# A change to a kernel

A Trainium2 kernel in raw Bass. Each change is traced through the code before it is run; then its result is given, and at the end why.

## The inputs

From the reference program:

~~~python
kernel_name = 'mk_adj_resnorm_d4_adj_r2_c228e2'
~~~

The reference program's inputs, by name, type and shape:

~~~text
x: float32 [4096, 64]
adj: int32 [4096, 4096]
L0_gnn_entity_embs: float32 [4096, 64]
L0_gnn_W: float32 [64, 64]
L0_gnn_a: float32 [128, 1]
L1_gnn_W: float32 [64, 64]
L1_gnn_a: float32 [128, 1]
L2_gnn_a: float32 [128, 1]
L3_gnn_a: float32 [128, 1]
~~~

## The kernel

This version passes the check below. Parts that the changes do not touch are left out, as marked.

~~~python
import math
from contextlib import ExitStack
import concourse.bass as bass
from concourse import mybir
ALU = mybir.AluOpType
ACT = mybir.ActivationFunctionType
AX = mybir.AxisListType
F32 = mybir.dt.float32
BF16 = mybir.dt.bfloat16
U8 = mybir.dt.uint8
I32 = mybir.dt.int32
U16 = mybir.dt.uint16
F8 = mybir.dt.float8e4
RMAX = bass.bass_isa.ReduceOp.max
P = 128
SLOPE = (0.2, 0.2, 0.01, 0.2)
ELU, NONE, RELU = "elu", "none", "relu"
OUTPUT = (ELU, ELU, NONE, RELU)
EPS = 1e-5
MAX_BOUND = 32.0
STEP = 270 / 16
KS = 32
LEVEL = 13.5
RANGE = 500.0
MAX_SQUARES = 1e8
GUARD = 39.75
TOP = 10.0
W_TOP = 60.0
LOW = 120.0
# ... lines 30 to 36 stand in the diff
NEGATIVE_AT = (6, 0)
TURN_FROM = (2, 0, -2)
EMPTY_AFTER = (3, 2, 0)
COUNT_AT = (5, 3, 1)
NONE_AT = (7, 7, 5)
BOTH_AT = (7, 7, 6)
NATURAL_AT = (1, 2)
ROWS_OUT_AT, ROWS_IN_AT = 4, 5
TERMS_AT, PRODUCTS_AT, EVACUATE_AT, SPLIT_AT = 24, 28, 29, 29
LAGS = (7,) * 10 + (6,) * 4 + (5,) * 14 + (6, 6, 7, 7)
LAST_LAGS = (7,) * 10 + (6,) * 4 + (5,) * 4 + (4,) * 14
LAG = 7
SUMS_AT, TURN_AT, TURNED_AT = 8, 10, 12
MAGIC = float(0x5F3759DF)
def build(nc, x, adj, ent, W0, a0, W1, a1, a2, a3, out):
    N, F = x.shape
    NB = N // P
    SB = 4
    NS = NB // SB
    CW = SB * P
    F1 = F + 1
    RING = 4
    URING = 8
    CHUNK = 2048
    NCH = N // CHUNK
    LAYERS = 4
    HALF = N // 2
    TR = 4
    MR = 4
    STEPS = 2 * (LAYERS - 1)
    HB = NB // 2
    NT = NB // SB
    ctx = ExitStack()
    with ctx:
        def sb(name, shape, dt):
            return ctx.enter_context(nc.sbuf_tensor(name, shape, dt))
        def ps(name):
            return ctx.enter_context(nc.psum_tensor(name, [P, 512], F32))
        def sem(name):
            return ctx.enter_context(nc.semaphore(name))
        h = [sb("h0", [P, NB, F1], F32), sb("h1", [P, NB, F1], F32)]
        agg = sb("agg", [P, NB, F1], F32)
        tmp = sb("tmp", [P, NB, F1], F32)
        identf = sb("identf", [P, P], F32)
        negb = sb("negb", [P, P], BF16)
        onesf = sb("onesf", [P, P], F32)
        picks = sb("picks", [65, P], BF16)
        wmat = sb("wmat", [F, 2, F], F32)
        acol = sb("acol", [F, LAYERS, 2], F32)
        arep = sb("arep", [F, 2 * LAYERS, P], F32)
        wt = sb("wt", [F, 2, F], F32)
        wrow = sb("wrow", [P, LAYERS, 2, F], F32)
        E = sb("E", [F1, 2, F1], F32)
        colsum = sb("colsum", [F1, P], F32)
        meanrow = sb("meanrow", [P, F1], F32)
        scol = sb("scol", [P, NB], F32)
        dcol = sb("dcol", [P, NB], F32)
        ycol = sb("ycol", [P, NB], F32)
        st = sb("st", [P, 8, NB], F32)
        ext = sb("ext", [P, 4], F32)
        exta = sb("exta", [P, 4], F32)
        drow = sb("drow", [P, N], F32)
        nat = sb("nat", [P, 2, SB, N], BF16)
        ring = sb("ring", [P, 4 * SB * CW], F32)
        rmax = sb("rmax", [P, SB, NCH], F32)
        sm = sb("sm", [P, 8, SB], F32)
        wsum = sb("wsum", [P, LAYERS, 2], F32)
        rT = sb("rT", [P, NB], F32)
        diag = sb("diag", [P, 4, SB, P], F32)
        stg = sb("stg", [P, 2, NB, CW], U8)
        numF = sb("numF", [P, 2 * CW], F32)
        bins = sb("bins", [P, CW], BF16)
        both = sb("both", [KS, CW], BF16)
        fold = sb("fold", [P, F], F32)
        foldb = sb("foldb", [P, KS], BF16)
        onesb = sb("onesb", [KS, P], BF16)
        pick4 = sb("pick4", [P, 1], F32)
        count_row = sb("count_row", [P, P], F32)
        lane = sb("lane", [P, 32], F32)
        base = sb("base", [P, 1], F32)
        ccol = sb("ccol", [P, NB], F32)
        warep = sb("warep", [F, P], F32)
        steps = sb("steps", [P, KS], F32)
        empty = sb("empty", [KS, NS], F32)
# ... lines 121 to 126 stand in the diff
        dless = sb("dless", [P, NB], F32)
        wcol = sb("wcol", [P, NB], F32)
        rcol = sb("rcol", [P, NB], F32)
        exps = ring[:, :].rearrange("p (r k i) -> p r k i", r=4, k=SB)
        U = ring[:, 0:4096].rearrange("p (r i) -> p r i", r=URING)
        junk = ring[:, 4096:5120].bitcast(BF16)
        xrow = ring[:, 5120:6144].rearrange("p (h i) -> p h i", h=2)
        s2hi = ring[0:65, 6144:6656].bitcast(BF16).rearrange("p (h i) -> p h i", h=2)
        s2r = ring[0:65, 6656:7168]
        s2mid = ring[0:65, 7168:7424].bitcast(BF16)
        s2rows = ring[0:65, 7424:7936].bitcast(BF16).rearrange("p (h i) -> p h i", h=2)
        numT = numF[0:F1, 0:CW]
        ent_t = ring[:, 4096:6144].rearrange("p (b f) -> p b f", f=F)
        x_t = ring[:, 6144:8192].rearrange("p (b f) -> p b f", f=F)
        xT = [diag[0:F, c].rearrange("p k j -> p (k j)") for c in range(SB)]
        VW = [nat[:, 1, k].bitcast(F32).rearrange("p (b f) -> p b f", f=F) for k in range(2)]
        MT = sb("MT", [F, 2 * F], F32)
        EF = sb("EF", [P, 2, F1], F32)
        T = nat[:, 0].rearrange("p k j -> p (k j)").bitcast(F32).rearrange("p (t i) -> p t i", t=TR)
        TP = ring[:, :].rearrange("p (t i) -> p t i", t=TR)
        VD = nat[:, 1, 2, 0:2048].bitcast(F32).rearrange("p (b f) -> p b f", f=32)
        IND = nat[:, 1, 2, 2048:2048 + NB * KS].rearrange("p (b k) -> p b k", k=KS)
        N16 = [nat[:, 0, k].rearrange("p (q j) -> p q j", j=NB) for k in range(SB)]
        N8 = [nat[:, 0, k].bitcast(U8).rearrange("p (q j) -> p q j", j=2 * NB)[:, :, 0:NB] for k in range(SB)]
        NW = [nat[:, 0, k].bitcast(F32).rearrange("p (q t) -> p t q", t=2 * NT) for k in range(SB)]
        M = [stg[:, m].rearrange("p b i -> p (b i)") for m in range(2)]
        MW = [M[m].bitcast(U16).rearrange("p (t i) -> p t i", t=NT) for m in range(2)]
        M8 = [M[m].bitcast(F8).rearrange("p (t i k) -> p t i k", t=NT, k=SB) for m in range(2)]
        mring = [M[u // 2][:, HALF * SB * (u % 2):HALF * SB * (u % 2 + 1)] for u in range(MR)]
        mtile = [mring[u].bitcast(F8).rearrange("p (i k) -> p i k", k=SB) for u in range(MR)]
        Wall = ctx.enter_context(nc.psum_tensor("Wall", [P, RING * 512], F32))
        Rall = ctx.enter_context(nc.psum_tensor("Rall", [P, 2 * 512], F32))
        Wp = [Wall[:, 512 * i:512 * i + 512] for i in range(RING)]
        rowp = [Rall[:, 512 * i:512 * i + 512] for i in range(2)]
        accp = [ps("accp0"), ps("accp1")]
        Qn = Rall[:, :].rearrange("p (c x) -> p c x", c=2)
        Qa = Rall[:, :].rearrange("p (b f) -> p b f", f=F)
        Qw = Rall[:, 0:2 * F].rearrange("p (t f) -> p t f", f=F)
        Qs = Rall[:, 512:640].rearrange("p (k b) -> p k b", b=HB)
        rowD = nc.dram_tensor("rowD", [N], F32, kind="Internal").ap()
        row_q = rowD.rearrange("(b q p) -> q b p", q=4, p=32)
        maskT = nc.dram_tensor("maskT", [P, NB * N], U8, kind="Internal").ap()
        loaded0 = sem("loaded0")
        loaded = sem("loaded")
        entities_loaded = sem("entities_loaded")
        x_loaded = sem("x_loaded")
        setup_pe = sem("setup_pe")
        setup_dve = sem("setup_dve")
        hready = sem("hready")
        out_ready = sem("out_ready")
        adj_v = adj.rearrange("(p b) j -> b p j", b=NB)
        nat_j = nat[:, :, :, :].rearrange("p h k (j b) -> p h k b j", b=NB)
        drow_b = drow[:, :].rearrange("p (j b) -> p b j", b=NB)
        x_v = x.rearrange("(p b) f -> p b f", b=NB)
        ent_v = ent.rearrange("(p b) f -> p b f", b=NB)
        out_v = out.rearrange("(p b) f -> p b f", b=NB)
        mask_v = maskT.rearrange("p (b i) -> p b i", b=NB)
        mask_t = maskT.rearrange("p (t i) -> p t i", t=NT)
        path = {n: sem(n) for n in (
            "diag_d", "drow_mm", "drow_ok", "cs_mm", "cs_ok", "mr_mm", "mr_ok",
            "binned", "diag_ok", "rows_mm", "rows_ev", "rows_ok", "turned", "saved", "stored0", "stored1",
            "w_full", "u_full", "p_full", "acc_full", "numt_ok", "nat_mm", "agg_ok")}
        L = [path | {n: sem(f"{n}_{l}") for n in (
            "ext_ready", "ext_all", "elu_in", "elu_out", "left", "go") + tuple(
                f"landed{i}" for i in range(2))} for l in range(LAYERS)]
        Z = {n: sem("z_" + n) for n in (
            "ext_ready", "ext_all", "squares", "squares_all", "zeroed", "w_ready", "lev_ready", "cols_ready",
            "values_ready", "ind_ready", "x_kept", "s_turned", "s_out", "s_rows", "warep_ok", "xt_mm", "xt_ok", "row_mm", "row_ok", "binned", "turned", "evacuated", "counted",
            "bins", "folded", "levels", "x_ok", "e_full", "t_used", "num_ok", "nat_mm", "agg_ok",
            "y_full", "stored0", "stored1", "adj0", "adj1", "adj2", "adj3", "left", "go", "x_again")}
        C = {n: sem(n) for n in (
            "choice", "recips", "summed", "scaled", "activated", "squared", "normed",
            "d_ready", "q_ready", "w_ready", "vw_ready", "s_ready", "r_ready", "r_turned", "r_out", "rows",
            "tiles", "ptiles", "p_max", "used", "lifted", "w_lifted", "q_free", "v_ready", "filled", "row_free", "num_ok", "turned_mm", "turned_ok", "half_out") + tuple(
# ... lines 201 to 208 left out
        DVE_B = tuple(b for b in range(NB) if b not in POOL_B)
        ND, NP = len(DVE_B), len(POOL_B)
        def made(g, b):
            return g * ND + sum(1 for m in DVE_B if m < b), g * NP + sum(1 for m in POOL_B if m < b)
        def number(d, blocks):
            return d // len(blocks) * NB + blocks[d % len(blocks)]
# ... lines 215 to 229 left out
        def _(sp):
# ... lines 231 to 251 left out
            def mask_load(n):
                g, t = n // NT, n % NT
                at = HALF * SB * (g % 2)
                sp.dma_start(mring[n % MR], mask_t[:, t, at:at + HALF * SB]).then_inc(C[f"mask{n % MR}"], 16)
            def out_rows(f):
                half = f % 2
                sp.wait_ge(C["r_turned"], f + 1)
                for q in range(4):
                    sp.dma_start(row_q[q, HB * half:HB * half + HB, :],
                                 rT[32 * q + HB * half:32 * q + HB * half + HB, :]).then_inc(C["r_out"], 16)
            def in_rows(f):
                i = slice(HALF * (f % 2), HALF * (f % 2) + HALF)
                sp.wait_ge(C["r_out"], 16 * 4 * (f + 1))
                sp.dma_start(drow[:, i], rowD[i].partition_broadcast(P)).then_inc(C["rows"], 16)
            def fast():
                sp.wait_ge(Z["stored1"], 16 * NS // 2)
                sp.wait_ge(Z["y_full"], NB * NS)
                for n in range(2, STEPS * NT):
                    if n >= MR:
                        d, q = made((n - MR) // NT, (n - MR) % NT * SB + SB)
# ... lines 272 to 274 left out
                    f = (n - MR) // NT + 1
                    if f < STEPS and n % NT == (MR + ROWS_OUT_AT) % NT and n >= MR:
                        out_rows(f)
                    if f < STEPS and n % NT == (MR + ROWS_IN_AT) % NT and n >= MR:
                        in_rows(f)
            def others():
                for u in range(2):
                    sp.wait_ge(C[f"mask{u}"], 16)
                sp.wait_ge(C["rows"], 16)
# ... lines 284 to 292 left out
            for s in range(NS):
                sp.wait_ge(Z["evacuated"], 2 * SB * (s + 1))
                sp.dma_start(mask_t[:, :, CW * SB * s:CW * SB * (s + 1)],
                             M[s % 2].rearrange("p (t i) -> p t i", t=NT)).then_inc(Z[f"stored{s % 2}"], 16)
                if s == 1:
# ... lines 298 to 300 left out
                    i = slice(2 * CW, N)
                    sp.wait_ge(Z["s_out"], 16 * 4)
                    sp.dma_start(drow[:, i], rowD[i].partition_broadcast(P)).then_inc(Z["s_rows"], 16)
            sp.wait_ge(Z["stored0"], 16 * NS // 2)
            sp.wait_ge(Z["stored1"], 16 * (NS // 2 - 1))
            sp.wait_ge(Z["y_full"], NB * (NS - 1))
            sp.wait_ge(Z["counted"], NS - 1)
            out_rows(0)
            in_rows(0)
            for n in range(2):
                mask_load(n)
            branch(sp, fast, others)
            for half in range(2):
                sp.wait_ge(C["half_out"], half + 1)
                b = slice(HB * half, HB * half + HB)
                sp.dma_start(out_v[:, b], h[dst(LAYERS - 1)][:, b, 0:F]).then_inc(out_ready, 16)
            sp.wait_ge(out_ready, 32)
        @block.gpsimd
        def _(pool):
            def adj_load(s, k):
                pool.dma_start(nat[:, 0, k, :], adj_v[s * SB + k]).then_inc(Z[f"adj{k}"], 16)
            nc.gpsimd.memset(VD[:, :, :], 0.0).then_inc(Z["zeroed"], 1)
            pool.wait_ge(loaded0, 32)
            adj_load(0, 0)
            pool.wait_ge(entities_loaded, 16)
            for k in range(1, SB):
                adj_load(0, k)
            def binarise0(s, k):
                pool.wait_ge(Z[f"adj{k}"], 16 * (s + 1))
                nc.gpsimd.tensor_scalar(N8[k], N16[k], MASK, 0.0, ALU.min, ALU.max).then_inc(Z["binned"], 1)
            def next_load(s, k):
                pool.wait_ge(Z["turned"], 2 * (SB * s + k + 1))
                adj_load(s + 1, k)
            def general(l):
                S = L[l]
                def load(s, half):
                    for k in range(SB):
                        pool.dma_start(nat[:, half, k, :], adj_v[s * SB + k]).then_inc(
                            S[f"landed{half}"], 16)
                load(0, 0)
                load(1, 1)
                with pool.Fori(1, NS // 2) as J:
                    pool.wait_ge(S["turned"], J * 2 * NB - NB)
                    load(J * 2, 0)
                    pool.wait_ge(S["turned"], J * 2 * NB)
                    load(J * 2 + 1, 1)
            def extremes(l):
                S = L[l]
                pool.wait_ge(S["ext_ready"], 1)
                nc.gpsimd.partition_all_reduce(exta[:, 0:2], ext[:, 0:2], P, RMAX).then_inc(S["ext_all"], 1)
            def others():
                for l in range(LAYERS):
                    extremes(l)
                    general(l)
                    pool.drain().then_inc(L[l]["left"], 1)
                    if l + 1 < LAYERS:
                        pool.wait_ge(L[l]["go"], 1)
                        pool.drain()
            pool.wait_ge(Z["ext_ready"], 1)
            nc.gpsimd.partition_all_reduce(exta[:, 0:2], ext[:, 0:2], P, RMAX).then_inc(Z["ext_all"], 1)
            pool.wait_ge(x_loaded, 16)
            nc.gpsimd.tensor_copy(h[0][:, :, 0:F], x_t).then_inc(Z["x_kept"], 1)
            pool.wait_ge(Z["squares"], 1)
            nc.gpsimd.partition_all_reduce(exta[:, 3:4], ext[:, 3:4], P, RMAX).then_inc(Z["squares_all"], 1)
            for k in range(SB):
                next_load(0, k)
            for s in range(1, NS):
                binarise0(s, 0)
                for k in range(1, SB):
                    binarise0(s, k)
                    if s + 1 < NS:
                        next_load(s, k - 1)
# ... lines 373 to 392 stand in the diff
                pool.wait_ge(C["p_max"], q + 1)
                nc.gpsimd.tensor_tensor(TP[:, q % TR, :], TP[:, q % TR, :], mtile[n % MR][:, :, b % SB],
# ... lines 395 to 405 stand in the diff
            pe.wait_ge(setup_dve, 1)
            pe.wait_ge(loaded0, 32)
            nc.tensor.matmul(Wp[3][0:F, 0:F], wmat[:, 0, :], identf[0:F, 0:F], start=True,
                             stop=True).then_inc(setup_pe, 1)
            pe.wait_ge(setup_dve, 2)
            nc.tensor.matmul(Wp[2][:, 0:F], arep[:, 1, :], wt[:, 0, :], start=True, stop=True).then_inc(setup_pe, 1)
            nc.tensor.matmul(Wp[3][0:F, P:2 * P], wt[:, 0, :], arep[:, 0, :], start=True, stop=True).then_inc(
                setup_pe, 1)
            def colsums(l):
                S = L[l]
                V = h[src(l)]
                e = E[:, 1 if l == 1 else 0, :]
                for b in range(NB):
                    mm = nc.tensor.matmul(accp[0][0:F1, 0:P], V[:, b, :], onesf[:, :], start=(b == 0), stop=(b == NB - 1))
                mm.then_inc(S["cs_mm"], 1)
                pe.wait_ge(S["cs_ok"], 1)
                nc.tensor.matmul(accp[0][:, 0:F1], colsum[:, :], e, start=True, stop=True).then_inc(S["mr_mm"], 1)
            def tile(g, b):
                values = VW[(1 + g // 2) % 2]
                if b % HB == 0:
                    pe.wait_ge(C["vw_ready"], (g // 2) * 2 + 1 + b // HB)
                d, q = made(g, b)
                if b in POOL_B:
                    pe.wait_ge(C["ptiles"], q + 1)
                    t = TP[:, q % TR, :]
                else:
                    pe.wait_ge(C["tiles"], d + 1)
                    t = T[:, d % TR, :]
                for c in range(SB):
                    a = F * (c % 2)
                    if b == 0 and g and a == 0:
                        pe.wait_ge(C["num_ok"], 2 * g - 1 + c // 2)
                    mm = nc.tensor.matmul(accp[c // 2][a:a + F, :], values[:, b, :],
                                          t[:, CW * c:CW * c + CW], start=(b == 0), stop=(b == NB - 1))
                mm.then_inc(C["used"], 1)
            def natural(g, p):
                e = 1 if 1 + g // 2 == 1 else 0
                if p == 0:
                    pe.wait_ge(C["num_ok"], 2 * g + 2)
                    pe.wait_ge(C["q_free"], g + 1)
                else:
                    pe.wait_ge(C["turned_ok"], 2 * g + 1)
                for c in range(2):
                    a = F * c
                    for k in range(SB):
                        at = CW * p + P * k
                        mm = nc.tensor.matmul(rowp[c][:, F1 * k:F1 * k + F1],
                                              numF[a:a + F, at:at + P], EF[a:a + F, e, :], start=True, stop=True)
                mm.then_inc(C["turned_mm"], 1)
            def fast():
                for g in range(STEPS):
                    for b in range(NB):
                        tile(g, b)
                        if g == 0 and b == 1:
                            natural0(NS - 1)
                        if g and b in NATURAL_AT:
                            natural(g - 1, NATURAL_AT.index(b))
                for p in range(2):
                    natural(STEPS - 1, p)
            def others():
                for l in range(LAYERS):
                    pe.wait_ge(hready, l + 1)
                    general(l)
                    pe.drain().then_inc(L[l]["left"], 1)
                    if l + 1 < LAYERS:
                        pe.wait_ge(L[l]["go"], 1)
                        pe.drain()
            def general(l):
                S = L[l]
                V = h[src(l)]
                e = E[:, 1 if l == 1 else 0, :]
# ... lines 477 to 608 left out
            def sums0(s, t):
                n = NT * s + t
# ... lines 611 to 618 left out
                for k in range(SB):
                    a = F * (k % 2)
                    nc.tensor.matmul(num[a:a + F, :], VW[0][:, SB * t + k, :], exps[:, n % 4, k, :],
                                     start=(t == 0 and k < 2), stop=(t == NT - 1 and k >= 2))
                for k in range(SB):
                    mm = nc.tensor.matmul(den[32 * k:32 * k + 32, :], VD[:, SB * t + k, :], exps[:, n % 4, k, :],
                                          start=(t == 0), stop=(t == NT - 1))
                mm.then_inc(Z["t_used"], 1)
            def natural0(s):
                pe.wait_ge(Z["num_ok"], 2 * s + 2)
                bank = sums_of(s)[0]
                for k in range(SB):
                    nc.tensor.matmul(bank[:, F1 * k:F1 * k + F], numF[:, P * k:P * k + P], fold[:, :],
                                     start=True, stop=True)
                    mm = nc.tensor.matmul(bank[:, F1 * k + F:F1 * k + F1], numF[:, CW + P * k:CW + P * k + P],
                                          pick4[:, :], start=True, stop=True)
                mm.then_inc(Z["nat_mm"], 1)
            def first():
                for c in range(2):
                    turn_x(c)
                for c in range(2):
                    s_row(c)
                for k in range(SB):
                    turn0(0, k)
                count(0)
                fold_bins(0)
                levels(0)
                turns = {NT * s + k + TURN_FROM[min(s, 2)]: (s + 1, k) for s in range(NS - 1) for k in range(SB)}
                for s in range(NS):
                    more, at = s + 1 < NS, COUNT_AT[min(s, 2)]
                    for t in range(NT):
                        if NT * s + t in turns:
                            turn0(*turns[NT * s + t])
                        sums0(s, t)
                        if s == 0 and t in (1, 5):
                            more_weights(t // 5)
                        if t == 2 and s:
                            natural0(s - 1)
                        if more and t == at:
                            count(s + 1)
                        if more and t == at + 1:
                            fold_bins(s + 1)
                        if more and t == at + 2:
                            levels(s + 1)
            first()
            pe.drain().then_inc(Z["left"], 1)
            branch(pe, fast, others)
        @block.scalar
        def _(act):
            for l, a in ((1, a1), (2, a2), (3, a3)):
                act.dma_start(acol[:, l, :], a.rearrange("(t f) o -> f (t o)", t=2),
                              allow_slow_non_contiguous=True).then_inc(loaded, 16)
            act.dma_start(wmat[:, 1, :], W1).then_inc(loaded, 16)
            def colsums(l):
                S = L[l]
                act.wait_ge(S["cs_mm"], 1)
                nc.scalar.activation(colsum[:, :], accp[0][0:F1, 0:P], ACT.Copy).then_inc(S["cs_ok"], 1)
                act.wait_ge(S["mr_mm"], 1)
                nc.scalar.activation(meanrow[:, :], accp[0][:, 0:F1], ACT.Copy).then_inc(S["mr_ok"], 1)
            def blocks(half, one):
                for b in range(HB * half, HB * half + HB):
                    one(slice(b, b + 1))
            def negative_exp():
                B = slice(0, HB)
                act.wait_ge(C["recips"], 1)
                nc.scalar.activation(tmp[:, B, 0:F], tmp[:, B, 0:F], ACT.Exp)
                act.drain().then_inc(C["activated"], 1)
            def fill(g):
                act.wait_ge(C["rows"], 16 * (g + 1))
                if g == 0:
                    act.wait_ge(Z["agg_ok"], NS - 1)
                for m in range(2):
                    if g and m == 0:
                        act.wait_ge(C["row_free"], g)
                    if g and m == 1:
                        act.wait_ge(C["tiles"], ND * g)
# ... lines 695 to 700 stand in the diff
                A, below = agg[:, B, 0:F], tmp[:, B, 0:F]
                if l:
                    g = f - 2
                    act.wait_ge(C["used"], NB * (g + 1))
                    for b in range(2):
                        nc.scalar.activation(numF[:, CW * b:CW * b + CW], accp[b][:, :],
# ... lines 707 to 715 stand in the diff
                    act.drain()
                    nc.scalar.activation(Qa, below, ACT.Exp, scale=-1.0)
# ... lines 718 to 723 stand in the diff
                blocks(half, lambda b: nc.scalar.activation(h[dst(l)][:, b, 0:F], agg[:, b, 0:F], ACT.Square,
                                                            bias=fst[:, 3, b], accum_out=fst[:, 4, b]))
                act.drain()
                nc.scalar.activation(fst[:, 6, B], fst[:, 4, B], ACT.Ln, scale=1.0 / F, bias=eps[:, 0:1])
                act.drain()
# ... lines 729 to 748 stand in the diff
                                                            scale=fst[:, 7, b], bias=fst[:, 8, b]))
            def column_weights(f):
                l, half = parts(f)
                B = slice(HB * half, HB * half + HB)
                slope = SLOPE[l + 1]
                act.wait_ge(C["d_ready"], f + 1)
                nc.scalar.activation(qcol[:, (l + 1) % 2, B], dless[:, B], ACT.Exp, scale=1.0 - slope).then_inc(
# ... lines 756 to 761 stand in the diff
                act.wait_ge(C["s_ready"], f + 1)
                nc.scalar.activation(rcol[:, B], scol[:, B], ACT.Exp, scale=SLOPE[l + 1] - 1.0)
                act.drain().then_inc(C["r_ready"], 1)
            def weights(f):
                column_weights(f)
                row_weights(f)
# ... lines 768 to 777 stand in the diff
                    act.drain().then_inc(L[l]["left"], 1)
                    exp_of_negative(l)
                    if l + 1 < LAYERS:
                        act.wait_ge(L[l]["go"], 1)
                        act.drain()
            def exp_of_negative(l):
                S = L[l]
                if OUTPUT[l] == ELU:
                    act.wait_ge(S["elu_in"], 1)
                    nc.scalar.activation(tmp[:, :, 0:F], tmp[:, :, 0:F], ACT.Exp).then_inc(S["elu_out"], 1)
            def general(l):
                S = L[l]
                for c in range(N // CW):
                    act.wait_ge(S["drow_mm"], c + 1)
                    nc.scalar.activation(drow_b[:, SB * c:SB * c + SB, :],
                                         rowp[c % 2][:, :].rearrange("p (b j) -> p b j", b=SB), ACT.Copy).then_inc(
                        S["drow_ok"], 1)
                colsums(l)
                def save(s, half, use, t):
                    if t == 0:
                        act.wait_ge(S[f"stored{half}"], use * 16 + 16)
                    act.wait_ge(S["turned"], s * NB + t + 1)
                    nc.scalar.activation(stg[:, half, t, :], Wp[t % RING][:, :], ACT.Relu,
                                         bias=1.0).then_inc(S["saved"], CW // NB)
                def exponential(s, b):
                    act.wait_ge(S["u_full"], s * NB + b + 1)
                    nc.scalar.activation(U[:, b % URING, :], U[:, b % URING, :], ACT.Exp,
                                         bias=dcol[:, b:b + 1]).then_inc(S["p_full"], 1)
                def evacuate_rows(s, half):
                    act.wait_ge(S["rows_mm"], 2 * s + 1)
                    nc.scalar.activation(s2hi[:, half, :], rowp[0][0:65, :], ACT.Copy).then_inc(S["rows_ev"], 1)
                    nc.scalar.activation(s2rows[0:1, half, :], rowp[0][0:1, :], ACT.Copy).then_inc(S["rows_ev"], 1)
                    act.wait_ge(S["rows_mm"], 2 * s + 2)
                    nc.scalar.activation(xrow[:, half, :], rowp[1][:, :], ACT.Copy).then_inc(S["rows_ev"], 1)
                def sums(s, half):
                    act.wait_ge(S["acc_full"], s + 1)
                    nc.scalar.activation(numT[:, :], accp[half][0:F1, :], ACT.Copy).then_inc(S["numt_ok"], 1)
                def turned_sums(s, bank):
                    act.wait_ge(S["nat_mm"], s + 1)
                    nc.scalar.activation(agg[:, bass.ts(s, SB), :],
                                         bank[:, 0:SB * F1].rearrange("p (k f) -> p k f", k=SB),
                                         ACT.Copy).then_inc(S["agg_ok"], 1)
                def super_block(s, half, use, first=False, last=False):
                    for t in range(2, NB):
                        save(s, half, use, t)
                        exponential(s, t - 2)
                        if t == SUMS_AT and not first:
                            sums(s - 1, 1 - half)
                        if t == TURNED_AT and not first:
                            turned_sums(s - 1, rowp[0])
                        if t == EVACUATE_AT and not last:
                            evacuate_rows(s + 1, 1 - half)
                    for t in range(2):
                        if not last:
                            save(s + 1, 1 - half, use + (1 if half else 0), t)
                        exponential(s, NB - 2 + t)
                evacuate_rows(0, 0)
                for t in range(2):
                    save(0, 0, 0, t)
                super_block(0, 0, 0, first=True)
                with act.Fori(0, NS // 2 - 1) as J:
                    super_block(J * 2 + 1, 1, J)
                    super_block(J * 2 + 2, 0, J + 1)
                super_block(NS - 1, 1, NS // 2 - 1, last=True)
                sums(NS - 1, 1)
                turned_sums(NS - 1, accp[0])
            def x_out(c):
                act.wait_ge(Z["xt_mm"], c + 1)
                nc.scalar.activation(xT[c % SB], Wp[c % 2][0:F, :], ACT.Copy).then_inc(Z["xt_ok"], 1)
            def s_row(c):
                act.wait_ge(Z["row_mm"], c + 1)
                cs = slice(CW * c, CW * c + CW)
                nc.scalar.activation(drow[:, cs], accp[c][:, :], ACT.Identity, scale=1.0 - SLOPE[0],
                                     bias=lev[:, 1:2]).then_inc(Z["row_ok"], 1)
            def powers(s, t):
                n = NT * s + t
                for k in range(SB):
                    b = SB * t + k
                    act.wait_ge(Z["y_full"], SB * n + k + 1)
                    e = nc.scalar.activation(exps[:, n % 4, k, :], exps[:, n % 4, k, :], ACT.Exp,
                                             bias=ycol[:, b:b + 1]).then_inc(Z["e_full"], 1)
            def evacuate0(s, k):
# ... lines 860 to 862 left out
                for m in range(2):
                    act.wait_ge(Z["turned"], 2 * (SB * s + k) + m + 1)
                    nc.scalar.activation(MW[s % 2][:, SB * m:SB * m + SB, 2 * P * k:2 * P * k + 2 * P],
                                         rowp[m][:, :].bitcast(U16).rearrange("p (t i) -> p t i", t=SB),
                                         ACT.Copy, scale=float(ONE)).then_inc(Z["evacuated"], 1)
            def none_above(s):
                act.wait_ge(Z["counted"], s + 1)
                nc.scalar.activation(bins[:, :], accp[1][:, :], ACT.Exp, scale=-64.0).then_inc(Z["bins"], 1)
            def none_in_both(s):
                act.wait_ge(Z["folded"], s + 1)
                nc.scalar.activation(both[:, :], accp[1][0:KS, :], ACT.Exp, scale=100.0, bias=lev[0:KS, 0:1],
                                     accum_out=empty[:, s:s + 1]).then_inc(Z["bins"], 1)
            def sums_out(s):
                if s:
                    act.wait_ge(Z["nat_mm"], s)
                act.wait_ge(Z["t_used"], NT * (s + 1))
                for m in range(2):
                    nc.scalar.activation(numF[:, CW * m:CW * m + CW], sums_of(s)[m][:, :],
                                         ACT.Copy).then_inc(Z["num_ok"], 1)
            def natural_out(s):
                act.wait_ge(Z["nat_mm"], s + 1)
                nc.scalar.activation(agg[:, SB * s:SB * s + SB, :], sums_of(s)[0][:, 0:SB * F1].rearrange(
                    "p (k f) -> p k f", k=SB), ACT.Copy).then_inc(Z["agg_ok"], 1)
            def first():
                act.wait_ge(setup_pe, 3)
                nc.scalar.activation(warep[:, :], Wp[3][0:F, P:2 * P], ACT.Copy).then_inc(Z["warep_ok"], 1)
# ... lines 889 to 895 left out
                nc.scalar.activation(wcol[:, :], dcol[:, :], ACT.Exp, scale=SLOPE[0],
                                     bias=lev[:, 3:4]).then_inc(Z["w_ready"], 1)
# ... lines 898 to 904 left out
                for s in range(NS):
                    more, m = s + 1 < NS, min(s, 2)
                    for t in range(NT):
# ... lines 908 to 928 left out
        def _(dve):
# ... lines 930 to 1001 left out
            def constants():
# ... lines 1003 to 1012 left out
                v.tensor_scalar(qcol[:, 0, :], dcol[:, :], exta[:, 1:2], None, ALU.add)
# ... lines 1014 to 1052 left out
            def first_invert():
                B = slice(0, HB)
# ... lines 1055 to 1058 left out
                v.tensor_tensor(A, A, rows_of(fst[:, 0, B], HB), ALU.mult)
# ... lines 1060 to 1064 left out
            def first_add_up():
                B = slice(0, HB)
# ... lines 1067 to 1076 left out
            def invert(f, p):
                l, half = parts(f)
                if l == 0:
                    B = slice(HB, NB)
                    if p == 0:
# ... lines 1082 to 1085 left out
                        v.tensor_tensor(Qa, Qa, rows_of(fst[:, 0, B], HB), ALU.mult)
# ... lines 1087 to 1092 left out
                b = slice(HB * half + 2 * SB * p, HB * half + 2 * SB * p + 2 * SB)
# ... lines 1094 to 1103 left out
            def add_up(f):
                l, half = parts(f)
                B = slice(HB * half, HB * half + HB)
# ... lines 1107 to 1123 left out
            def scores(f):
                l, half = parts(f)
                B = slice(HB * half, HB * half + HB)
                dve.wait_ge(C["w_lifted"], f)
                for t, col in ((1, fst[:, 1, B]), (0, fst[:, 9, B])):
                    v.tensor_tensor(tmp[:, B, 0:F], agg[:, B, 0:F],
                                    Qw[:, t, :].unsqueeze(1).to_broadcast([P, HB, F]), ALU.mult)
# ... lines 1131 to 1133 left out
            def deviations(f):
                l, half = parts(f)
                B = slice(HB * half, HB * half + HB)
# ... lines 1137 to 1165 left out
            def value_weights(f):
                l, half = parts(f)
                B = slice(HB * half, HB * half + HB)
# ... lines 1169 to 1173 left out
            def last_add_up():
                B = slice(HB, NB)
                A, H = agg[:, B, 0:F], h[res(LAYERS - 1)][:, B, 0:F]
                dve.wait_ge(C["normed"], STEPS - 1)
# ... lines 1178 to 1183 left out
            def half_score(f, t, col):
                l, half = parts(f)
                B = slice(HB * half, HB * half + HB)
                v.tensor_tensor(tmp[:, B, 0:F], h[dst(l)][:, B, 0:F],
                                wrow[:, l + 1, t, :].unsqueeze(1).to_broadcast([P, HB, F]), ALU.mult)
# ... lines 1189 to 1191 left out
            def columns(f):
                l, half = parts(f)
                B = slice(HB * half, HB * half + HB)
# ... lines 1195 to 1197 left out
            def row_scores(f):
                l, half = parts(f)
                B = slice(HB * half, HB * half + HB)
# ... lines 1201 to 1211 left out
            def center(f):
                l, half = parts(f)
                B = slice(HB * half, HB * half + HB)
                A, Z = agg[:, B, 0:F], tmp[:, B, 0:F]
                v.tensor_tensor(A, A, rows_of(fst[:, 3, B], HB), ALU.add)
# ... lines 1217 to 1223 left out
            def norm(f):
                l, half = parts(f)
                B = slice(HB * half, HB * half + HB)
                A, Z = agg[:, B, 0:F], tmp[:, B, 0:F]
                rsqrt(fst[:, 7, B], fst[:, 5, B], fst[:, 6, B])
                v.tensor_tensor(h[dst(l)][:, B, 0:F], A, rows_of(fst[:, 7, B], HB), ALU.mult)
# ... lines 1230 to 1234 left out
            def tile(g, b):
                half, par = g % 2, (1 + g // 2) % 2
                n, d = (g * NB + b) // SB, made(g, b)[0]
                if b == min(m for m in DVE_B if m >= b // SB * SB):
                    dve.wait_ge(C[f"mask{n % MR}"], 16 * (n // MR + 1))
                if d >= TR:
                    dve.wait_ge(C["used"], number(d - TR, DVE_B) + 1)
                ends = b in (DVE_B[0], DVE_B[-1])
                for m in range(2 if ends else 1):
                    i = slice(HALF // 2 * m, HALF // 2 * m + HALF // 2) if ends else slice(0, HALF)
                    if b == DVE_B[0]:
                        dve.wait_ge(C["filled"], 2 * g + m + 1)
                    e = v.scalar_tensor_tensor(
                        out=T[:, d % TR, i], in0=Wall[:, i], scalar=qcol[:, par, b:b + 1],
# ... lines 1249 to 1252 left out
            def step(g):
                f = g + 1
                first, second, third, fourth, fifth, sixth, seventh = STAGES_AT[g % 2]
                more = f < STEPS
                for b in range(NB):
                    if b == 0:
                        dve.wait_ge(C["q_ready"], g // 2 * 2 + 1)
                    if b == HB:
                        dve.wait_ge(C["q_ready"], g // 2 * 2 + 2)
# ... lines 1262 to 1277 left out
            def fast():
                for g in range(STEPS):
                    step(g)
                for p in range(2):
                    invert(STEPS + 1, p)
                last_add_up()
                for stage in (center, norm):
                    stage(STEPS + 1)
                dve.drain().then_inc(C["half_out"], 1)
            def general(l):
# ... lines 1288 to 1305 left out
                def row_max(half, k, c):
                    dve.drain()
                    v.tensor_tensor_reduce(junk[:, :], drow[:, CHUNK * c:CHUNK * c + CHUNK],
                                           nat[:, half, k, CHUNK * c:CHUNK * c + CHUNK], 1.0, -3.0e38,
# ... lines 1310 to 1455 left out
            def guard_rows(s):
# ... lines 1457 to 1463 left out
                v.scalar_tensor_tensor(out=accp[0][:, :], in0=accp[1][:, :], scalar=lev[:, 5:6],
                                       in1=drow[:, cs], op0=ALU.add, op1=ALU.min)
                dve.drain().then_inc(Z["x_ok"], 1)
            def weights0(s, t):
                n = NT * s + t
                if t == 0:
                    dve.wait_ge(Z["evacuated"], 2 * SB * (s + 1))
                if n >= 4:
                    dve.wait_ge(Z["t_used"], n - 3)
# ... lines 1473 to 1477 left out
            def thresholds():
                v.tensor_tensor(IND[:, :, :], qcol[:, 0, :].unsqueeze(2).to_broadcast([P, NB, KS]),
# ... lines 1480 to 1502 left out
            def next_rows():
                turn_rows(0)
                dve.wait_ge(C["w_ready"], 1)
                B0 = slice(0, HB)
                v.tensor_tensor(VW[1][:, B0, 0:F - 1], h[0][:, B0, 0:F - 1],
                                wcol[:, B0].unsqueeze(2).to_broadcast([P, HB, F - 1]), ALU.mult)
                v.tensor_copy(VW[1][:, B0, F - 1:F], wcol[:, B0].unsqueeze(2))
                dve.drain().then_inc(C["vw_ready"], 1)
            def first():
# ... lines 1512 to 1520 left out
                for s in range(NS):
                    for t in range(NT):
# ... lines 1523 to 1527 left out
                        if s + 1 < NS and t == NT - 1:
# ... lines 1529 to 1555 left out
~~~

## The check

Each version is built for the chip and then run in the instruction-level simulator with its race detector on. The run must end, and the outputs must be finite and agree with the reference within bounds. A version can fail by a data race, a semaphore race, a deadlock, NaN or inf, wrong values, a read of memory that it has not written, or a refusal by the build. The simulator fills memory that was never written with NaN and refuses most reads of bytes that still belong to an earlier tile.

## Change 1, to the kernel above

~~~diff
--- before.py
+++ after.py
@@ -30,7 +30,6 @@
 MASK = 1.0
 ONE = 56
 POOL_B = (2, 6, 9, 13, 16, 20, 23, 27, 30)
-BIG = 3.0e38
 STAGES_AT = ((7, 8, 11, 12, 15, 17, 19), (7, 8, 11, 12, 15, 17, 19))
 FILL_AT = 6
 FIRST_AT = (((5, 5), 0), ((6, 1), 1), ((6, 2), 2), ((6, 3), 3), ((6, 5), 4), ((6, 6), 5), ((7, 1), 7), ((7, 5), 6))
@@ -121,6 +120,7 @@
         lev = sb("lev", [P, 8], F32)
         choice = sb("choice", [P, 1], I32)
         qcol = sb("qcol", [P, 2, NB], F32)
+        qneg = sb("qneg", [P, 2, NB], F32)
         fst = sb("fst", [P, 10, NB], F32)
         bound = sb("bound", [P, 6, LAYERS - 1], F32)
         eps = sb("eps", [P, 1], F32)
@@ -373,20 +373,6 @@
                 if s + 1 < NS:
                     next_load(s, SB - 1)
             pool.drain().then_inc(Z["left"], 1)
-            def larger(g, b):
-                half, par = g % 2, (1 + g // 2) % 2
-                q = made(g, b)[1]
-                if b == POOL_B[0]:
-                    pool.wait_ge(C["rows"], 16 * (g + 1))
-                    pool.wait_ge(C["q_ready"], g // 2 * 2 + 1)
-                if b == min(m for m in POOL_B if m >= HB):
-                    pool.wait_ge(C["q_ready"], g // 2 * 2 + 2)
-                if q < TR:
-                    pool.wait_ge(Z["t_used"], NT * NS - TR + q + 1)
-                else:
-                    pool.wait_ge(C["used"], number(q - TR, POOL_B) + 1)
-                nc.gpsimd.tensor_scalar(TP[:, q % TR, :], drow[:, HALF * half:HALF * half + HALF],
-                                        BIG, qcol[:, par, b:b + 1], ALU.min, ALU.max).then_inc(C["p_max"], 1)
             def masked(g, b):
                 n, q = (g * NB + b) // SB, made(g, b)[1]
                 pool.wait_ge(C[f"mask{n % MR}"], 16 * (n // MR + 1))
@@ -395,11 +381,8 @@
                                         ALU.mult).then_inc(C["ptiles"], 1)
             def fast():
                 for g in range(STEPS):
-                    larger(g, POOL_B[0])
-                    for m in range(NP):
-                        if m + 1 < NP:
-                            larger(g, POOL_B[m + 1])
-                        masked(g, POOL_B[m])
+                    for b in POOL_B:
+                        masked(g, b)
             branch(pool, fast, others)
         @block.tensor
         def _(pe):
@@ -695,6 +678,20 @@
                     at = HALF * (g % 2) + HALF // 2 * m
                     nc.scalar.activation(Wall[:, HALF // 2 * m:HALF // 2 * m + HALF // 2],
                                          drow[:, at:at + HALF // 2], ACT.Copy).then_inc(C["filled"], 1)
+            def larger(g, m):
+                if g == STEPS:
+                    return
+                half, par, b = g % 2, (1 + g // 2) % 2, POOL_B[m]
+                q = made(g, b)[1]
+                if q < TR:
+                    act.wait_ge(Z["t_used"], NT * NS - TR + q + 1)
+                else:
+                    act.wait_ge(C["used"], number(q - TR, POOL_B) + 1)
+                nc.scalar.activation(TP[:, q % TR, :], drow[:, HALF * half:HALF * half + HALF], ACT.Relu,
+                                     bias=qneg[:, par, b:b + 1])
+                act.drain()
+                nc.scalar.activation(TP[:, q % TR, :], TP[:, q % TR, :], ACT.Identity,
+                                     bias=qcol[:, par, b:b + 1]).then_inc(C["p_max"], 1)
             def close(f):
                 l, half = parts(f)
                 B = slice(HB * half, HB * half + HB)
@@ -707,9 +704,12 @@
                                              ACT.Copy).then_inc(C["num_ok"], 1)
                 if f == STEPS + 1:
                     return
+                g = f - 1
                 if l == 0:
                     act.wait_ge(Z["agg_ok"], NS)
                     nc.scalar.activation(Qa, A, ACT.Copy).then_inc(C["lifted"], 1)
+                for m in (2, 3):
+                    larger(g, m)
                 act.wait_ge(C["recips"], f + 1)
                 if OUTPUT[l] == ELU:
                     nc.scalar.activation(below, A, ACT.Relu, scale=-1.0)
@@ -718,6 +718,8 @@
                 else:
                     nc.scalar.activation(Qa, A, ACT.Copy)
                 act.drain().then_inc(C["activated"], 1)
+                if half == 0:
+                    larger(g, 4)
                 act.wait_ge(C["summed"], f + 1)
                 if l < LAYERS - 1:
                     nc.scalar.activation(Qw, wrow[:, l + 1, :, :], ACT.Copy).then_inc(C["w_lifted"], 1)
@@ -729,20 +731,32 @@
                 nc.scalar.activation(Qs[:, 0, :], fst[:, 6, B], ACT.Exp, scale=-0.5)
                 nc.scalar.activation(fst[:, 7, B], fst[:, 6, B], ACT.Exp, scale=-0.5)
                 act.drain().then_inc(C["squared"], 1)
+                if half == 0:
+                    larger(g, 5)
                 if l == LAYERS - 1:
+                    for m in range(6, NP):
+                        larger(g, m)
                     act.wait_ge(C["scaled"], f)
                     normalise(f)
                     act.drain().then_inc(C["half_out"], 1)
                     return
                 column_weights(f)
+                if half:
+                    larger(g, 4)
                 act.wait_ge(C["v_ready"], f)
                 blocks(half, lambda b: nc.scalar.activation(VW[(l + 1) % 2][:, b, 0:F - 1], agg[:, b, 0:F - 1],
                                                             ACT.Identity, scale=fst[:, 5, b], bias=fst[:, 6, b]))
                 nc.scalar.activation(VW[(l + 1) % 2][:, B, F - 1:F], wcol[:, B].unsqueeze(2), ACT.Copy)
                 act.drain().then_inc(C["vw_ready"], 1)
+                if half:
+                    larger(g, 5)
+                larger(g, 6)
                 row_weights(f)
+                larger(g, 7)
                 normalise(f)
                 act.drain().then_inc(C["normed"], 1)
+                for m in range(8, NP):
+                    larger(g, m)
             def normalise(f):
                 l, half = parts(f)
                 blocks(half, lambda b: nc.scalar.activation(h[dst(l)][:, b, 0:F], agg[:, b, 0:F], ACT.Identity,
@@ -756,6 +770,8 @@
                     C["q_ready"], 1)
                 nc.scalar.activation(wcol[:, B], dless[:, B], ACT.Exp, scale=slope)
                 act.drain().then_inc(C["w_ready"], 1)
+                nc.scalar.activation(qneg[:, (l + 1) % 2, B], qcol[:, (l + 1) % 2, B], ACT.Copy, scale=-1.0)
+                act.drain()
             def row_weights(f):
                 l, half = parts(f)
                 B = slice(HB * half, HB * half + HB)
@@ -768,10 +784,14 @@
             def fast():
                 sums_out(NS - 1)
                 natural_out(NS - 1)
+                for m in range(2):
+                    larger(0, m)
                 for f in range(1, STEPS + 2):
                     close(f)
                     if f < STEPS:
                         fill(f)
+                        for m in range(2):
+                            larger(f, m)
             def others():
                 for l in range(LAYERS):
                     general(l)
~~~

### Trace

1. The hunks, in order.
 - `BIG` is deleted.
 - `qneg` [P, 2, NB] F32 is added (SBUF).
 - Pool's `larger` is removed, with its waits on `rows`, `q_ready`, `t_used`, `used` and its `p_max` increment. Pool's `fast` keeps only `masked`.
 - ACT gets `larger(g, m)`: Relu(drow − q) into `TP[q % TR]`, a drain, then Identity + q in place with the `p_max` increment.
 - `close` gets calls of `larger(f-1, m)` at several places.
 - `column_weights` writes `qneg = -qcol`, then drains.
 - ACT's `fast` calls `larger(0, 0..1)` before the loop and `larger(f, 0..1)` after `fill(f)`.

2. Space. `x_t` spans 2048 words as (b f), and POOL_B reaches 30, so NB = 32, F = 64, N = 4096. Per-partition bytes:
 - h 16640, agg and tmp 16640, identf to acol 2080, arep 4096, wt to meanrow 3852;
 - scol/dcol/ycol 384, st 1024, ext and exta 32, drow 16384, nat 65536, ring 32768;
 - rmax to rT 320, diag 8192, stg 32768, numF 4096, bins and both 2048, fold to pick4 580;
 - count_row to warep 1284, steps and empty 160, lev, choice, qcol 292, qneg 256, fst 1280, bound and eps 76, dless/wcol/rcol 384, MT and EF 1032.

 The sum is 212204. The Trainium skill (SBUF) puts the usable part at about 208 KiB = 212992. Rounding the odd sizes to 32 B adds about 244, giving 212448. It still fits, narrowly.

3. Operands. Relu and Identity take [P,1] biases `qneg[:, par, b:b+1]` and `qcol[...]` in SBUF with an SBUF F32 input and output of 2048 elements. The page on ScalarE allows per-partition bias pointers. `Copy, scale=-1.0` is exact. The in-place Identity has the same access pattern on both sides. Legal. Whether a left-out line still uses `BIG` cannot be seen; no printed line does.

4. Values. Is relu(r − q) + q close to max(r, q)? For r ≤ q it is q exactly. For r > q there are two fp32 roundings, each relative to a number no larger than r. The error is around 1e-7. The lost `min BIG` matters only for an r above `BIG` or not finite, and DVE's tiles read the same rows through Wall without a printed clamp. Closed.

5. Who writes `qneg` and `drow` before `larger(0, 0)`? Par is 1, b = 2. `natural_out(NS-1)` precedes it on ACT and waits `nat_mm` = NS. PE issues that `natural0` only after tiles (0,0) and (0,1). Tile (0,0) waits `vw_ready` 1, which `next_rows` gives after C `w_ready` 1, and the only printed increment of that is in `column_weights`. So `column_weights(0)` must precede on ACT, in `first`, whose body is left out. The first DVE tile waits `filled`, so `fill(0)`, with its wait on `rows` 16, must also come earlier. Does the `w_ready` increment come before `qneg`? Yes, but `qneg` follows in the same ACT stream with a drain, before `larger`. Closed.

6. `qneg` by trips.
 - f = 1 (half 1): m = 2,3 are b = 9,13, half 0, written at f = 0. m = 4 (b = 16) comes after `column_weights(1)`. Good.
 - f = 2, g = 1: par still 1, both halves written. m = 4,5 run before `column_weights(2)`, which writes par 0.
 - f = 3, g = 2: par 0. m = 0..3 read half 0 from f = 2; m = 4 follows `column_weights(3)`.
 - f = 5, g = 4: par 1, half 1 rewritten before m = 4. f = 6, g = 5: par 1, all written.

 Overwriting par 1 at f = 4 comes after the reads of g = 1 on the same in-order engine, with drains between. Overwriting `qcol` at f = 4 follows `used` ≥ 96, which covers DVE's reads for g ≤ 2.

7. Order of `p_max`. For every g the calls go m = 0,1 then 2,3,4,5,6,7,8: half 1 puts 4 after `column_weights`, 5 and 6 after `vw_ready`; half 0 puts 4 after `activated`, 5 after `squared`; f = 6 puts 6..8 there too. So there are nine increments per g, q ascending, from one engine. `close(7)` returns before any `larger`. Pool's wait `p_max` ≥ q + 1 is matched one for one.

8. Is TP safe? q = 0 waits `t_used` 61, i.e. n = 60, slot 0; q = 3 waits 64. From q = 4 the wait is `used` of the tile four earlier, after PE's read, itself after Pool's `ptiles`. Between Relu and Identity stands `act.drain()`. Closed.

9. `drow` being rewritten while ACT reads? `in_rows(2)` is at n = 17; the load of n = 17 is computed from `made(1, 24)`, with its wait lines left out. The `q` there is a count of Pool tiles. `ptiles` at that count implies all of g = 0's `masked`, hence `p_max`, hence both ACT instructions. RAW: `fill(f)` waits `rows` 16(f+1) on ACT before `larger(f, ·)`. Ordered as far as printed.

10. Deadlock: ACT now blocks on PE.
 - m = 0,1 of g wait for b = 20, 23 of step g−1. All nine of that step are already issued by the end of `close(g)`.
 - m = 2,3 wait b = 27, 30 of g−1, covered by `used` ≥ 32g at the head of `close`; `num_ok` is raised before them, so PE can start step g.
 - m = 4 waits b = 2. PE needs DVE tiles 0 and 1, m = 0, and `natural(g-1, 0)` after b = 1 with `num_ok` 2g and `q_free` g.
 - m = 5 waits b = 6; DVE's stages begin at b = 7.

11. Later ones. m = 6 waits b = 9, m = 7 b = 13, m = 8 b = 16. Before b = 16 in an even g PE needs `vw_ready` g+2 = f+1, and ACT raises it before m = 5. In the other direction, DVE at b = 19 (index 14) waits `used` of index 10, b = 14, needing only m ≤ 3, which ACT issues before `recips`. So DVE's tile waits up to b = 19 need no m ≥ 4. By m = 7 ACT has raised `r_ready`; by m = 8 also `normed`, except at f = 6, where `normalise` comes later but ends in `half_out`, awaited by SP. PE's b = 16 there needs DVE tile 15, whose own wait is b = 10. No cycle is found.

12. `fill(f)` waits `tiles` ND·f: all nine `larger` of that step are already issued, so DVE can finish it. SP's load of n = 9 needs blocks up to 24, m ≤ 6. Mask waits remain in `masked`, so Pool loses no needed wait.

13. Weighing. No fault stands. The remaining doubt is in left-out lines (the bodies of `first`, DVE's stage waits, SP's tile waits) and the thin SBUF margin. The riskiest new access is ACT's read of `qneg[:, 1, 16]` in `close(1)`, closed by `if half: larger(g, 4)` standing after `column_weights(f)` and its drain. The forecast is a pass.

Verdict before the run: it passes the check (chance of passing: 86 in 100).

### Result

The version passed the check. It also gave the right result on a Trainium2 chip.

## Why change 1 passed

A near version read memory that it had not written, or went out of bounds:

~~~text
RuntimeError: Attempt to read data for sbuf tensor qneg (id: 54) accessed memory that's uninitialized
~~~

From that version to this one:

~~~diff
--- before.py
+++ after.py
@@ -719,5 +719,6 @@
                     nc.scalar.activation(Qa, A, ACT.Copy)
                 act.drain().then_inc(C["activated"], 1)
-                larger(g, 4)
+                if half == 0:
+                    larger(g, 4)
                 act.wait_ge(C["summed"], f + 1)
                 if l < LAYERS - 1:
@@ -731,5 +732,6 @@
                 nc.scalar.activation(fst[:, 7, B], fst[:, 6, B], ACT.Exp, scale=-0.5)
                 act.drain().then_inc(C["squared"], 1)
-                larger(g, 5)
+                if half == 0:
+                    larger(g, 5)
                 if l == LAYERS - 1:
                     for m in range(6, NP):
@@ -740,4 +742,6 @@
                     return
                 column_weights(f)
+                if half:
+                    larger(g, 4)
                 act.wait_ge(C["v_ready"], f)
                 blocks(half, lambda b: nc.scalar.activation(VW[(l + 1) % 2][:, b, 0:F - 1], agg[:, b, 0:F - 1],
@@ -745,4 +749,6 @@
                 nc.scalar.activation(VW[(l + 1) % 2][:, B, F - 1:F], wcol[:, B].unsqueeze(2), ACT.Copy)
                 act.drain().then_inc(C["vw_ready"], 1)
+                if half:
+                    larger(g, 5)
                 larger(g, 6)
                 row_weights(f)
~~~

The new reads most exposed are the biases `qneg[:, par, b:b+1]`. Only `column_weights` writes `qneg`, and it writes 16 columns of one parity per call (`HB` = 16, `B = slice(HB * half, HB * half + HB)`).

In `close(1)`, g = 0, so par = 1. m = 2 and 3 are blocks 9 and 13, in the half that f = 0 wrote. m = 4 is block 16, the first column of the other half, which only `column_weights(1)` inside this same `close` fills. `if half: larger(g, 4)` stands after that call and its `act.drain()`; m = 5 (block 20) follows `vw_ready`.

In the near version `larger(g, 4)` stood unconditionally before `column_weights(f)`. At f = 1 it read `qneg[:, 1, 16]` before any write, which fits the message's uninitialised `qneg`. The message gives no column, so 16 is likely. Block 20, and par 0 at f = 3, had the same fault.

For half 0 the early calls are sound: at f = 2, par is still 1 and both halves are filled.

The deciding rule comes from the code and the message: a bias column must be written before its first read.

The trace in hindsight. The forecast was right. Step 6 decided it: it followed parity and half by trips and placed m = 4 after `column_weights(1)`; step 13 named `qneg[:, 1, 16]`, the likely column of the near version's failing read. The recount agrees: 212204 bytes, 212448 with rounding, under about 208 KiB; m = 4 waits block 2; DVE index 14 waits block 14; load n = 9 needs m ≤ 6. The build settles the space doubt, and the ended run settles the cycle doubt of steps 10 and 11 for this schedule. Steps 5, 9 and 11 leaned on left-out lines: the place of `column_weights(0)` and `fill(0)`, SP's tile waits and DVE's stage waits.

To carry over. When a derived copy such as `qneg` is filled half by half and its readers are spread through the function that fills it, map each reader's block and parity to the call that writes it, starting with the first trip of each parity.
